# A change to a kernel

A Trainium2 kernel in raw Bass. Each change is traced through the code before it is run; then its result is given, and at the end why.

## The inputs

From the reference program:

~~~python
kernel_name = 'mk_xattn_ffn_d4_seqx_r4_09db22'
~~~

The reference program's inputs, by name, type and shape:

~~~text
x: float32 [4, 512, 256]
ctx_1024: float32 [4, 64, 256]
L0_xattn_Wq: float32 [256, 256]
L0_xattn_bq: float32 [256]
L0_xattn_Wkv: float32 [256, 512]
L0_xattn_bkv: float32 [512]
L0_xattn_Wo: float32 [256, 256]
L0_xattn_bo: float32 [256]
L0_ffn_router_w: float32 [256, 8]
L0_ffn_gate_proj: float32 [8, 256, 704]
L0_ffn_up_proj: float32 [8, 256, 704]
L0_ffn_down_proj: float32 [8, 704, 256]
L1_xattn_fm_w: float32 [16, 16]
L1_xattn_fm_b: float32 [16]
L1_xattn_fc_w: float32 [256, 512]
L1_xattn_fc_b: float32 [256]
L1_ffn_w_ln1: float32 [256]
L1_ffn_w_ln2: float32 [256]
L1_ffn_W_kvd: float32 [256, 64]
L1_ffn_W_qd: float32 [256, 64]
L1_ffn_W_ku: float32 [64, 128]
L1_ffn_W_qu: float32 [64, 128]
L1_ffn_W_vu: float32 [64, 256]
L1_ffn_W_ropeq: float32 [64, 128]
L1_ffn_W_ropek: float32 [256, 128]
L1_ffn_W_o: float32 [256, 256]
L1_ffn_Wg_s: float32 [256, 256]
L1_ffn_Wu_s: float32 [256, 256]
L1_ffn_Wd_s: float32 [256, 256]
L1_ffn_Wg_r: float32 [7, 256, 256]
L1_ffn_Wu_r: float32 [7, 256, 256]
L1_ffn_Wd_r: float32 [7, 256, 256]
L1_ffn_W_router: float32 [256, 7]
L1_ffn_routing_bias: float32 [7]
L2_ffn_w_gate: float32 [704, 256]
L2_ffn_w_up: float32 [704, 256]
L2_ffn_w_down: float32 [256, 704]
L3_xattn_w_q: float32 [256, 256]
L3_xattn_b_q: float32 [256]
L3_xattn_w_k: float32 [256, 256]
L3_xattn_b_k: float32 [256]
L3_xattn_w_v: float32 [256, 256]
L3_xattn_b_v: float32 [256]
L3_xattn_w_o: float32 [256, 256]
L3_xattn_b_o: float32 [256]
L3_ffn_Wg: float32 [256, 8]
L3_ffn_W1: float32 [8, 256, 512]
L3_ffn_W2: float32 [8, 256, 512]
L3_ffn_W3: float32 [8, 512, 256]
~~~

## The kernel

This version passes the check below. Parts that the changes do not touch are left out, as marked.

~~~python
from contextlib import ExitStack
import numpy as np
import concourse.bass as bass
from concourse import mybir
ALU = mybir.AluOpType
ACT = mybir.ActivationFunctionType
F32 = mybir.dt.float32
BF16 = mybir.dt.bfloat16
I32 = mybir.dt.int32
U32 = mybir.dt.uint32
AX_X = mybir.AxisListType.X
P = 128
B, S, D = 4, 512, 256
T = B * S // P
TB = S // P
KC = D // P
L = 64
H, HD = 16, 16
HC = H // KC
SCALE = HD ** -0.5
LAT = 64
HH = HD // 2
NE = 8
TOP = 2
# ... lines 25 to 31 left out
def _constants():
    p = np.arange(P)
    parts = {
# ... lines 35 to 61 left out
def within(n, count):
    return n if isinstance(n, int) else n.with_bounds(min_val=0, max_val=count - 1)
# ... lines 64 to 83 left out
def build(nc, ctx, ins, out):
    def sb(name, shape, dt=F32):
        return ctx.enter_context(nc.sbuf_tensor(name, shape, dt))
    consts = sb("consts", [P, ins["consts"].shape[1]])
    def const(k):
        return consts[:, CONST[k][0]:CONST[k][1]]
# ... lines 90 to 92 left out
    xn = sb("xn", [P, T, D])
# ... lines 94 to 118 left out
    def rows(name, n_in, n_out):
# ... lines 120 to 149 left out
    with ExitStack() as st:
        sem = Semaphores(nc, st, "p")
# ... lines 152 to 155 left out
        with nc.Block() as block:
            n_first = 5 + len(loads)
            @block.sync
            def _(sp):
                sp.dma_start(consts[:], ins["consts"]).then_inc(loaded, 16)
                sp.dma_start(x[:], ins["x"].rearrange("b (t p) d -> p (b t) d", p=P)).then_inc(loaded, 16)
                sp.dma_start(ctx_load[:], ins["ctx_1024"].rearrange("b l d -> (b l) d")
                             .rearrange("(k p) d -> p k d", p=P)).then_inc(loaded, 16)
                sp.dma_start(ctx_tok[:], ins["ctx_1024"].rearrange("b l d -> l b d")).then_inc(loaded, 16)
                sp.dma_start(w.fmb_row[:], ins["L1_xattn_fm_b"].partition_broadcast(P)).then_inc(loaded, 16)
                for dst, src in loads:
                    sp.dma_start(dst, src).then_inc(loaded, 16)
            @block.gpsimd
            def _(pool):
                pool.wait_ge(zeroed, 1)
                for h in range(HC):
                    pool.dma_start(w.fm[h * HD:(h + 1) * HD, h * HD:(h + 1) * HD],
                                   ins["L1_xattn_fm_wT"]).then_inc(diag, 16)
                    pool.dma_start(w.fmb[h * HD:(h + 1) * HD, :],
                                   ins["L1_xattn_fm_b"].rearrange("(p a) -> p a", a=1)).then_inc(diag, 16)
                pool.wait_ge(diag, 32 * HC)
            @block.vector
            def _(dve):
                nc.vector.memset(w.fm[:], 0.0).then_inc(zeroed, 1)
                dve.wait_ge(loaded, 16 * n_first)
                nc.vector.tensor_copy(ident_h[:], ident).then_inc(prep, 1)
                nc.vector.tensor_copy(causal_h[:], const("causal")).then_inc(prep, 1)
                nc.vector.tensor_copy(before_h[:], const("before")).then_inc(prep, 1)
                nc.vector.tensor_copy(ones_h[:], ones).then_inc(prep, 1)
                dve.wait_ge(diag, 32 * HC)
                nc.vector.tensor_scalar(w.fmb_neg[:], w.fmb[:], -1.0, None, ALU.mult).then_inc(prep, 1)
                dve.wait_ge(tr_done, 1)
                nc.vector.tensor_copy(ctxT[:].rearrange("p k b l -> p k (b l)"), tp[:]).then_inc(prep, 1)
                for k in range(KC):
                    nc.vector.tensor_copy(ctxT2[:, k], bcast(tp[:, k, :].rearrange("p (b l) -> p b l", b=B), 2, 2))\
                        .then_inc(prep, 1)
            @block.tensor
            def _(pe):
                pe.wait_ge(loaded, 16 * n_first)
                for t in range(B * L // P):
                    for k in range(KC):
                        last = nc.tensor.transpose(tp[:, k, t * P:(t + 1) * P], ctx_load[:, t, k * P:(k + 1) * P], ident)
                last.then_inc(tr_done, 1)
    def normalise(tag, x, xn, rms_weight=None, router=None, stats=None, stats_of_xn=None):
        with ExitStack() as st:
            sem = Semaphores(nc, st, tag)
            tmp = lambda n, s: st.enter_context(nc.sbuf_tensor(f"{tag}_{n}", s, F32))
            stats_done, step, rooted, xn_ready, turned, copied = (sem(n) for n in (
# ... lines 204 to 208 left out
            with nc.Block() as block:
                @block.vector
                def _(dve):
# ... lines 212 to 216 left out
                    nc.vector.tensor_tensor(dif[:], st6[:, :, 1], st6[:, :, 4], ALU.subtract).then_inc(step, 1)
                    nc.vector.tensor_tensor(m2[:], st6[:, :, 2], st6[:, :, 5], ALU.add).then_inc(step, 1)
                    dve.wait_ge(step, 3)
                    nc.vector.tensor_scalar(mean[:], mean[:], 0.5, None, ALU.mult).then_inc(step, 1)
                    nc.vector.tensor_tensor(dif[:], dif[:], dif[:], ALU.mult).then_inc(step, 1)
                    dve.wait_ge(step, 5)
                    nc.vector.tensor_scalar(dif[:], dif[:], 0.25, None, ALU.mult).then_inc(step, 1)
                    dve.wait_ge(step, 6)
                    nc.vector.scalar_tensor_tensor(var[:], m2[:], 1.0 / D, dif[:], ALU.mult, ALU.add).then_inc(step, 1)
# ... lines 226 to 228 left out
                    else:
                        nc.vector.tensor_tensor(dif[:], mean[:], mean[:], ALU.mult).then_inc(step, 1)
# ... lines 231 to 238 left out
                    for t in range(T):
                        if rms_weight is None:
                            nc.vector.tensor_scalar(xn[:, t, :], x[:, t, :], mean[:, t:t + 1], rstd[:, t:t + 1],
                                                    ALU.subtract, ALU.mult).then_inc(xn_ready, 1)
                        else:
                            nc.vector.scalar_tensor_tensor(xn[:, t, :], x[:, t, :], rstd[:, t:t + 1], rms_weight,
                                                           ALU.mult, ALU.mult).then_inc(xn_ready, 1)
# ... lines 246 to 252 left out
                def _(act):
                    act.preload_act_table(ACT.Sqrt)
                    act.wait_ge(step, 8 if rms_weight is None else 9)
                    nc.scalar.activation(root[:], var[:], ACT.Sqrt).then_inc(rooted, 1)
                    for t in range(T if stats_of_xn is None else 0):
                        act.wait_ge(turned, t + 1)
                        nc.scalar.copy(xnT[:, :, t * P:(t + 1) * P], tp[t % 4][:]).then_inc(copied, 1)
# ... lines 260 to 279 left out
    def cross_attention(tag, wq, wk, wv, wo, bq, bk, bv, bo, features=False):
        SG = 2 if features else 1
        VD = HD * SG
        OC = H * VD // P
        PAIRS = H // 2
        with ExitStack() as st:
            sem = Semaphores(nc, st, tag)
            tmp = lambda n, s: st.enter_context(nc.sbuf_tensor(f"{tag}_{n}", s, F32))
            ps = lambda n, s: st.enter_context(nc.psum_tensor(f"{tag}_{n}", s, F32))
            kd = tmp("kd", [P, B, SG, KC, HC, L])
            vd = tmp("vd", [P, B, PAIRS, 2, VD])
            sc = [ps(f"sc{j}", [P, KC, HC * L]) for j in range(2)]
# ... lines 292 to 294 left out
            tmp_p = lambda n, s: prep.enter_context(nc.sbuf_tensor(f"{tag}_{n}", s, F32))
            kT, vt, vz = tmp_p("kT", [P, SG, KC, B, L]), tmp_p("vt", [P, B, H, VD]), tmp_p("vz", [P, B, D])
            k_made, k_done, k_spread, v_made, v_done, v_exp, v_spread = (sem(n) for n in (
                "kmade", "kdone", "kspread", "vmade", "vdone", "vexp", "vspread"))
            with nc.Block() as block:
# ... lines 300 to 321 left out
                def _(act):
                    if features:
                        act.wait_ge(k_made, 1)
                        for s in range(SG):
                            nc.scalar.activation(kT[:, s].rearrange("p c b l -> p c (b l)"), qb[:], ACT.Exp,
                                                 bias=(w.fmb, w.fmb_neg)[s][:, 0:1], scale=(1.0, -1.0)[s])\
                                .then_inc(k_done, 1)
                        for b in range(B):
                            act.wait_ge(v_done, b + 1)
                            for s in range(SG):
                                nc.scalar.activation(vt[:, b, :, s * HD:(s + 1) * HD],
                                                     vz[:, b, :].rearrange("p (h d) -> p h d", d=HD), ACT.Exp,
                                                     scale=(1.0, -1.0)[s]).then_inc(v_exp, 1)
                @block.gpsimd
                def _(pool):
                    nc.gpsimd.tensor_tensor(x[:], x[:], bcast(bo[:], 1, T), ALU.add)
                @block.vector
                def _(dve):
                    if not features:
                        dve.wait_ge(k_made, 1)
                        for c in range(KC):
                            nc.vector.tensor_scalar(kT[:, 0, c].rearrange("p b l -> p (b l)"), qb[:, c, :],
                                                    bk[:, c:c + 1], SCALE, ALU.add, ALU.mult).then_inc(k_done, 1)
# ... lines 345 to 354 left out
                    dve.wait_ge(k_done, KC)
                    for b in range(B):
                        for s in range(SG):
                            for c in range(KC):
                                key = bcast(kT[:, s, c, b, :], 1, HC)
                                mask = bcast(const("head8"), 2, L)
                                nc.vector.tensor_tensor(kd[:, b, s, c], key, mask, ALU.mult).then_inc(k_spread, 1)
                    if features:
                        dve.wait_ge(k_spread, B * SG * KC)
                        nc.vector.tensor_scalar(kd[:].rearrange("p b s c h l -> p (b s c h l)"),
                                                kd[:].rearrange("p b s c h l -> p (b s c h l)"), D ** -0.5, None,
                                                ALU.mult).then_inc(k_spread, 1)
                        dve.wait_ge(v_exp, SG * B)
                    else:
                        dve.wait_ge(v_done, B)
# ... lines 370 to 374 left out
            qT = tmp("qT", [P, SG, KC, 2 * P])
# ... lines 376 to 379 left out
            q_made, q_done, sc_made, max_done, less_done, exp_done, sum_done, rec_done, pt_made, pt_half, o_made, \
                o_done, ot_made, ot_done, y_made, added = (sem(n) for n in (
                    "q", "qd", "sc", "max", "less", "exp", "sum", "rec", "pt", "ptd", "o", "od", "ot", "otd", "y", "added"))
            PAIR = T // 2
            with nc.Block() as block:
                @block.tensor
                def _(pe):
                    def queries(i):
                        for c in range(KC):
                            if features:
                                last = nc.tensor.matmul(qb[:, c, :], w.fm[:], xnT[:, c, bass.ts(i, 2 * P)], start=True, stop=True)
                            else:
                                for k in range(KC):
                                    last = nc.tensor.matmul(qb[:, c, :], wq[:, k, c * P:(c + 1) * P],
                                                            xnT[:, k, bass.ts(i, 2 * P)], start=(k == 0), stop=(k == KC - 1))
                        last.then_inc(q_made, 1)
                    def scores(i, j, b):
                        pe.wait_ge(q_done, (i + 1) * SG * KC)
# ... lines 398 to 402 left out
                        last.then_inc(sc_made, 1)
# ... lines 404 to 409 left out
                    def turn_probs(t, j):
                        pe.wait_ge(exp_done, t + 1)
# ... lines 412 to 423 left out
                    def values(t, j, b):
# ... lines 425 to 429 left out
                        last.then_inc(o_made, 1)
# ... lines 431 to 447 left out
                    queries(0)
                    scores(0, 0, 0)
                    body(0, first=True)
                    with pe.Fori(1, PAIR - 1) as i:
# ... lines 452 to 456 left out
                def _(act):
                    def queries(i):
                        act.wait_ge(q_made, i + 1)
                        for c in range(KC):
                            for s in range(SG):
                                nc.scalar.activation(qT[:, s, c, :], qb[:, c, :], ACT.Exp if features else ACT.Identity,
                                                     bias=(w.fmb, w.fmb_neg)[s][:, 0:1] if features else bq[:, c:c + 1],
                                                     scale=(1.0, -1.0)[s]).then_inc(q_done, 1)
                    def exponentials(t, j):
                        act.wait_ge(less_done, t + 1)
                        nc.scalar.activation(pr[j][:], pr[j][:], ACT.Exp).then_inc(exp_done, 1)
                    def copy_outputs(t, j):
                        act.wait_ge(ot_made, t + 1)
                        nc.scalar.copy(hoT[:].rearrange("p c q -> p (c q)"), ob[j][:]).then_inc(ot_done, 1)
                    def copy_probs(t, j):
                        for half in range(2):
                            act.wait_ge(pt_made, t * 2 + half + 1)
                            nc.scalar.copy(pT[:, 4 * half:4 * half + 4, :].rearrange("p r q -> p (r q)"), sc[j][:, half, :])\
                                .then_inc(pt_half, 1)
                    def body(i, first=False, last_pair=False):
# ... lines 477 to 480 left out
                        if not last_pair:
                            queries(i + 1)
# ... lines 483 to 488 left out
                    queries(0)
                    exponentials(0, 0)
                    body(0, first=True)
                    with act.Fori(1, PAIR - 1) as i:
# ... lines 493 to 496 left out
                def _(dve):
                    def less_maximum(t, j):
                        s3 = sc[j][:].rearrange("p c (h l) -> p (c h) l", l=L)
                        dve.wait_ge(sc_made, t + 1)
                        nc.vector.tensor_reduce(mx[:], s3, AX_X, ALU.max).then_inc(max_done, 1)
                        dve.wait_ge(max_done, t + 1)
                        nc.vector.tensor_tensor(pr[j][:], s3, bcast(mx[:], 2, L), ALU.subtract).then_inc(less_done, 1)
                    def sums(t, j):
                        dve.wait_ge(exp_done, t + 1)
                        nc.vector.tensor_reduce(sm[:], pr[j][:], AX_X, ALU.add).then_inc(sum_done, 1)
                        dve.wait_ge(sum_done, t + 1)
                        nc.vector.reciprocal(rs[j][:], sm[:]).then_inc(rec_done, 1)
                    def divide(t, j):
                        dve.wait_ge(rec_done, t + 1)
                        dve.wait_ge(o_made, t + 1)
                        nc.vector.tensor_tensor(ho[:], ob[j][:].rearrange("p (h d) -> p h d", d=VD),
                                                bcast(rs[j][:], 2, VD), ALU.mult).then_inc(o_done, 1)
# ... lines 514 to 519 left out
                    def body(i, first=False, last_pair=False):
                        t = i * 2
                        if not first:
                            divide(t - 1, 1)
# ... lines 524 to 526 left out
                        if not first:
                            add(t - 1)
                        divide(t, 0)
                        if not first:
                            statistics(t - 1)
                        sums(t + 1, 1)
                        if not last_pair:
                            less_maximum(t + 2, 0)
                        add(t)
                    less_maximum(0, 0)
                    body(0, first=True)
                    with dve.Fori(1, PAIR - 1) as i:
                        body(i)
                    body(PAIR - 1, last_pair=True)
                    divide(T - 1, 1)
                    statistics(T - 2)
# ... lines 543 to 555 stand in the diff
                @block.gpsimd
                def _(pool):
                    for t in (qa, qr, ka, kx, kr):
                        nc.gpsimd.memset(t[:], 0.0).then_inc(laid, 1)
                    nc.gpsimd.memset(va[:], 1.0).then_inc(laid, 1)
                @block.vector
                def _(dve):
                    heads = lambda m: m.rearrange("p (c h d) -> p c h d", c=KC, d=HH)
                    dve.wait_ge(laid, 6)
                    nc.vector.tensor_copy(qa[:, :, :, 0:HH], heads(w.qu[:]))
                    nc.vector.tensor_copy(qa[:, :, :, HH:HD], heads(w.ropeq[:]))
                    nc.vector.tensor_copy(ka[:, :, :, 0:HH], heads(w.ku[:]))
                    q = HH // 2
                    nc.vector.tensor_scalar(qr[:, :, :, HH:HH + q], heads(w.ropeq[:])[:, :, :, q:HH], -1.0, None, ALU.mult)
                    nc.vector.tensor_copy(qr[:, :, :, HH + q:HD], heads(w.ropeq[:])[:, :, :, 0:q])
                    for k in range(KC):
                        rk = heads(w.ropek[:, k, :])
                        nc.vector.tensor_copy(kx[:, k, :, :, HH:HD], rk)
                        nc.vector.tensor_scalar(kr[:, k, :, :, HH:HH + q], rk[:, :, :, q:HH], -1.0, None, ALU.mult)
                        nc.vector.tensor_copy(kr[:, k, :, :, HH + q:HD], rk[:, :, :, 0:q])
            with ExitStack() as s2:
                sem2 = Semaphores(nc, s2, f"{tag}p")
# ... lines 578 to 585 stand in the diff
                lat_made, lat_done, ka_made, kr_made, qa_made, qr_made, cos_k, sin_k, cos_q, sin_q, k_done, q_done, \
                    v_made, v_done = (sem2(n) for n in ("lat", "latd", "ka", "kr", "qa", "qr", "ck", "sk", "cq", "sq",
                                                        "k", "q", "v", "vd"))
                with nc.Block() as block:
                    @block.tensor
                    def _(pe):
                        for bank_read in (cos_k, sin_k, cos_q, sin_q, v_done):
                            pe.sem_inc(bank_read, 1)
                        with pe.Fori(0, B) as b:
                            tokens = lambda k: xnT[:, k, bass.ts(b, S)]
                            for n, wd in ((0, w.kvd), (1, w.qd)):
                                for k in range(KC):
                                    last = nc.tensor.matmul(lp[n][:], wd[:, k, :], tokens(k), start=(k == 0),
                                                            stop=(k == KC - 1))
                                last.then_inc(lat_made, 1)
                            pe.wait_ge(lat_done, b * 2 + 2)
                            for c in range(KC):
                                flat = lambda m: m.rearrange("p h d -> p (h d)")
                                pe.wait_ge(cos_k, b * KC + c + 1)
                                nc.tensor.matmul(pa[0][:], flat(ka[:, c]), lat[0][:], start=True, stop=False)
                                for k in range(KC):
                                    last = nc.tensor.matmul(pa[0][:], flat(kx[:, k, c]), tokens(k), start=False,
                                                            stop=(k == KC - 1))
                                last.then_inc(ka_made, 1)
                                pe.wait_ge(sin_k, b * KC + c + 1)
                                for k in range(KC):
                                    last = nc.tensor.matmul(pr_[0][:], flat(kr[:, k, c]), tokens(k), start=(k == 0),
                                                            stop=(k == KC - 1))
                                last.then_inc(kr_made, 1)
                                pe.wait_ge(cos_q, b * KC + c + 1)
                                nc.tensor.matmul(pa[1][:], flat(qa[:, c]), lat[1][:], start=True, stop=True)\
                                    .then_inc(qa_made, 1)
                                pe.wait_ge(sin_q, b * KC + c + 1)
                                nc.tensor.matmul(pr_[1][:], flat(qr[:, c]), lat[1][:], start=True, stop=True)\
                                    .then_inc(qr_made, 1)
                            pe.wait_ge(v_done, b + 1)
                            for t in range(TB):
                                last = nc.tensor.matmul(vp[:, t, :], lat[0][:, t * P:(t + 1) * P], w.vu[:],
                                                        start=True, stop=True)
                            last.then_inc(v_made, 1)
                    @block.scalar
                    def _(act):
                        with act.Fori(0, B) as b:
                            for n in range(2):
                                act.wait_ge(lat_made, b * 2 + n + 1)
                                nc.scalar.copy(lat[n][:], lp[n][:]).then_inc(lat_done, 1)
                            act.wait_ge(v_made, b + 1)
                            nc.scalar.copy(va[:, bass.ts(b, TB), :, 0:HD].rearrange("p t h d -> p (t h) d"),
# ... lines 634 to 667 stand in the diff
                sc = [ps2(f"sc{q}", [P, S]) for q in range(TB)]
                tp = [ps2(f"tp{n}", [P, TB, P]) for n in range(3)]
# ... lines 670 to 685 stand in the diff
                                nc.vector.tensor_reduce(nm[:, q:q + 1], sc[q][:, 0:(q + 1) * P], AX_X, ALU.max,
                                                        negate=True).then_inc(max_done, 1)
                        def copy(n):
                            dve.wait_ge(t_made, n * 3 + 2)
                            nc.vector.tensor_copy(pT[:, 4:7, :], tp[1][:, 0:3, :]).then_inc(t_copied, 1)
                        def divide(n):
                            dve.wait_ge(o_made, n + 1)
                            nc.vector.reciprocal(rc[:], ob[:, :, HD]).then_inc(rec_done, 1)
                            dve.wait_ge(rec_done, n + 1)
# ... lines 695 to 712 stand in the diff
                        act.preload_act_table(ACT.Exp)
                        with act.Fori(0, HEADS) as n:
                            for m, q in enumerate(reversed(range(TB))):
                                act.wait_ge(max_done, n * TB + m + 1)
                                nc.scalar.activation(pr[:, q, 0:(q + 1) * P], sc[q][:, 0:(q + 1) * P], ACT.Exp,
                                                     bias=nm[:, q:q + 1]).then_inc(exp_done, 1)
                            for g in (0, 2):
                                act.wait_ge(t_made, n * 3 + g + 1)
                                k = len(GROUPS[g])
                                nc.scalar.copy(pT[:, 4 * g:4 * g + k, :] if g < 2 else pT[:, 7:10, :], tp[g][:, 0:k, :])\
                                    .then_inc(t_copied, 1)
# ... lines 724 to 734 stand in the diff
                            for g, blocks in enumerate(GROUPS):
                                pe.wait_ge(exp_done, n * TB + (1, 2, 4)[g])
                                for q, k in blocks:
                                    last = nc.tensor.transpose(tp[g][:, place[q, k][1], :], pr[:, q, k * P:(k + 1) * P], ident)
                                last.then_inc(t_made, 1)
                        def values(n):
                            pe.wait_ge(t_copied, n * 3 + 3)
                            if positive(n):
                                pe.wait_ge(y_done, n)
                            for q in range(TB):
                                for k in range(q + 1):
                                    g, m = place[q, k]
                                    last = nc.tensor.matmul(ob[:, q, :], pT[:, (0, 4, 7)[g] + m, :],
                                                            va[:, within(n >> 4, B) * TB + k, n & 15, :], start=(k == 0), stop=(k == q))
                            last.then_inc(o_made, 1)
# ... lines 750 to 753 left out
                        with pe.Fori(1, HEADS - 1) as n:
# ... lines 755 to 757 left out
                        turn(HEADS - 1)
                        values(HEADS - 1)
            project_tokens(f"{tag}o", y, w.o1, x)
    def project_tokens(tag, y, wo, x):
        with ExitStack() as st:
            sem = Semaphores(nc, st, tag)
            yT = [st.enter_context(nc.sbuf_tensor(f"{tag}_yT{j}", [P, KC, P], F32)) for j in range(2)]
            tp = [st.enter_context(nc.psum_tensor(f"{tag}_tp{j}", [P, KC, P], F32)) for j in range(2)]
            op = [st.enter_context(nc.psum_tensor(f"{tag}_op{j}", [P, D], F32)) for j in range(2)]
            turned, copied, made, added = sem("turned"), sem("copied"), sem("made"), sem("added")
            with nc.Block() as block:
# ... lines 769 to 788 left out
                def _(act):
                    for t in range(T):
                        act.wait_ge(turned, t + 1)
                        if t >= 2:
                            act.wait_ge(made, t - 1)
                        nc.scalar.copy(yT[t % 2][:], tp[t % 2][:]).then_inc(copied, 1)
                @block.vector
                def _(dve):
                    for t in range(T):
                        dve.wait_ge(made, t + 1)
                        nc.vector.tensor_tensor(x[:, t, :], op[t % 2][:], x[:, t, :], ALU.add).then_inc(added, 1)
                        if t:
                            dve.wait_ge(added, t)
                            nc.vector.bn_stats(st6[:, t - 1, :], x[:, t - 1, :])
                    dve.wait_ge(added, T)
                    nc.vector.bn_stats(st6[:, T - 1, :], x[:, T - 1, :])
    def experts(tag, layer, x, wr, w_gate, w_up, w_down, F, rms_weight=None, shared=False, bias=None, outer=None,
# ... lines 806 to 809 left out
        assert NB % 2 == 1
        with ExitStack() as st:
            tmp = lambda n, s, dt=F32: st.enter_context(nc.sbuf_tensor(f"{tag}_{n}", s, dt))
# ... lines 813 to 816 left out
            with ExitStack() as s2:
                lp = s2.enter_context(nc.psum_tensor(f"{tag}_lp", [P, T, NE], F32))
                normalise(f"{tag}n", x, xn, rms_weight, (lp, wr, E), st6)
# ... lines 820 to 822 left out
            with ExitStack() as s2:
                sem = Semaphores(nc, s2, tag)
                got = s2.enter_context(nc.sbuf_tensor(f"{tag}_got", [P, RING, D], F32))
                shr = s2.enter_context(nc.sbuf_tensor(f"{tag}_shr", [P, T, D], F32)) if shared else None
                used, shr_got = sem("used"), sem("shr")
                if beside is not None:
                    beside.begin(s2)
                with nc.Block() as block:
                    if beside is not None:
                        @block.tensor
                        def _(pe):
                            beside.turn(pe)
                        @block.scalar
                        def _(act):
                            beside.copy(act)
                    @block.gpsimd
                    def _(pool):
                        if beside is not None:
                            beside.clear(pool)
                        for n in range(T * TOP):
                            if n >= RING:
                                pool.wait_ge(used, n - RING + 1 + (1 if shared else 0))
                            pool.indirect_dma_start(got[:, n % RING, :], None, y_slots[0:NB * P, :], bass.IndirectOffsetOnAxis(
                                ap=slot[n % TOP][:, n // TOP:n // TOP + 1], axis=0)).then_inc(rows_got[n % RING], 16)
                    @block.sync
                    def _(sp):
                        if beside is not None:
                            beside.load(sp)
                        if shared:
                            sp.dma_start(shr[:], y_slots[0:NS * P, :].rearrange("(t p) d -> p t d", p=P)).then_inc(shr_got, 16)
                    @block.vector
                    def _(dve):
# ... lines 855 to 859 left out
                        for n in range(T * TOP):
# ... lines 861 to 866 left out
                            nc.vector.scalar_tensor_tensor(into[:, t, :], got[:, n % RING, :], wt[k][:, t:t + 1], into[:, t, :],
                                                           ALU.mult, ALU.add).then_inc(used, 1)
# ... lines 869 to 872 left out
    def route(tag, lp, E, NS, wt, slot, owner, token, bias, x, outer):
        NB = NS + ROUTED
        with ExitStack() as st:
            sem = Semaphores(nc, st, f"{tag}r")
            tmp = lambda n, s, dt=F32: st.enter_context(nc.sbuf_tensor(f"{tag}r_{n}", s, dt))
            ps = lambda n, s: st.enter_context(nc.psum_tensor(f"{tag}r_{n}", s, F32))
# ... lines 879 to 881 left out
            both, base, pick = tmp("both", [P, T, NE], BF16), tmp("base", [P, T, NE]), [tmp(f"pick{k}", [P, T, NE]) for k in range(TOP)]
            sf = [tmp(f"sf{k}", [P, T]) for k in range(TOP)]
            cnt, over, nb, part, first = tmp("cnt", [P, NE]), tmp("over", [P, NE, T]), tmp("nb", [P, NE]), \
# ... lines 885 to 895 left out
            sent, hot, token_made = sem("sent"), sem("hot"), sem("token")
            lg_done, prob_done, max_done, idx_done, step, ranked, counted, weighed = (sem(n) for n in (
                "lgd", "prob", "max", "idx", "step", "rank", "count", "wt"))
            with nc.Block() as block:
# ... lines 900 to 917 left out
                def _(sp):
                    sp.dma_start(x_rows.rearrange("(t p) d -> p t d", p=P), xn[:]).then_inc(sent, 16)
                    sp.wait_ge(sent, 16)
                @block.gpsimd
                def _(pool):
                    if outer is not None:
                        nc.gpsimd.tensor_tensor(outer[:], outer[:], x[:], ALU.add)
                @block.scalar
                def _(act):
                    if bias is not None:
                        act.wait_ge(lg_done, 2)
                        nc.scalar.activation(lg[:, :, 0:E], lb[:, :, 0:E], ACT.Sigmoid).then_inc(prob_done, 1)
                    else:
                        act.wait_ge(weighed, 1)
                        for k in range(TOP):
                            nc.scalar.activation(wt[k][:], diff[:], ACT.Sigmoid, scale=(1.0, -1.0)[k]).then_inc(weighed, 1)
                @block.vector
                def _(dve):
# ... lines 936 to 943 left out
                    for t in range(T):
                        nc.vector.max(m8[:, t, :], lg[:, t, :]).then_inc(max_done, 1)
                    for t in range(T):
                        dve.wait_ge(max_done, t + 1)
# ... lines 948 to 955 left out
                    nc.vector.tensor_tensor(both[:], oh[0][:], oh[1][:], ALU.add).then_inc(step, 1)
                    if bias is None:
                        nc.vector.tensor_tensor(diff[:], m8[:, :, 0], m8[:, :, 1], ALU.subtract).then_inc(weighed, 1)
# ... lines 959 to 968 left out
                    nc.vector.tensor_tensor(over[:], bcast(cnt[:], 2, T), bcast(const("full"), 1, NE), ALU.is_gt).then_inc(step, 1)
# ... lines 970 to 972 left out
                    nc.vector.tensor_tensor(part[:], bcast(nb[:], 1, NE), const("tri8").rearrange("p (e f) -> p e f", e=NE),
                                            ALU.mult).then_inc(step, 1)
                    dve.wait_ge(step, 8)
                    nc.vector.tensor_reduce(first[:], part[:], AX_X, ALU.add).then_inc(step, 1)
# ... lines 977 to 986 left out
                    for k in range(TOP):
                        nc.vector.tensor_tensor(pick[k][:], oh[k][:], base[:], ALU.mult).then_inc(step, 1)
# ... lines 989 to 1035 left out
    def blocks(tag, w_gate, w_up, w_down, F, NB, experts_n, owner, token):
# ... lines 1037 to 1041 left out
        with ExitStack() as st:
            sem = Semaphores(nc, st, f"{tag}b")
            tmp = lambda n, s: st.enter_context(nc.sbuf_tensor(f"{tag}b_{n}", s, F32))
            ps = lambda n, s: st.enter_context(nc.psum_tensor(f"{tag}b_{n}", s, F32))
# ... lines 1046 to 1054 left out
            index_ready = sem("index")
            gu_in, d_in = ([sem(f"{n}{j}") for j in range(2)] for n in ("guin", "din"))
# ... lines 1057 to 1059 left out
            x_turned, x_copied, gate_made, up_made, sg_done, h_done, h_turned, h_copied, y_made, y_copied = (
                sem(n) for n in ("xt", "xc", "gate", "up", "sg", "h", "ht", "hc", "ymade", "yc"))
# ... lines 1062 to 1064 left out
            with nc.Block() as block:
                @block.sync
                def _(sp):
                    def expert(n):
                        return sp.value_load(owner[0:1, bass.ds(n, 1)], min_val=0, max_val=experts_n - 1)
                    def load_gate_up(e, j):
                        sp.dma_start(wg[j][:], w_gate[e].rearrange("(k p) f -> p k f", p=P)).then_inc(gu_in[j], 16)
                        sp.dma_start(wu[j][:], w_up[e].rearrange("(k p) f -> p k f", p=P)).then_inc(gu_in[j], 16)
                    def load_down(e, j):
                        sp.dma_start(wd[j][:, 0:FULL, :],
                                     w_down[e, 0:FULL * P, :].rearrange("(f p) d -> p f d", p=P)).then_inc(d_in[j], 16)
                        if F % P:
                            sp.dma_start(wd[j][0:F % P, FULL, :], w_down[e, FULL * P:F, :]).then_inc(d_in[j], 16)
                    def step(n, j, gate_up=True):
                        if gate_up:
                            e = expert(n + 2)
                            sp.wait_ge(up_made, n + 2)
                            load_gate_up(e, j)
                        e = expert(n + 1)
                        sp.wait_ge(y_made, n + 1)
                        load_down(e, 1 - j)
                    for used in (x_turned, up_made, y_made):
                        sp.sem_inc(used, 1)
# ... lines 1088 to 1238 left out
    def nearest_context(tag):
        with ExitStack() as st:
            sem = Semaphores(nc, st, tag)
            tmp = lambda n, s, dt=F32: st.enter_context(nc.sbuf_tensor(f"{tag}_{n}", s, dt))
            ps = lambda n, s: st.enter_context(nc.psum_tensor(f"{tag}_{n}", s, F32))
# ... lines 1244 to 1260 left out
                def _(pool):
                    nc.gpsimd.tensor_tensor(sqc[:], ctx_tok[:], ctx_tok[:], ALU.mult).then_inc(squared, 1)
# ... lines 1263 to 1343 left out
    def quantise(dve, jobs, done, base):
        J = len(jobs)
        v3 = lambda ap: ap.rearrange("p (b i) -> p b i", i=FP4_BLOCK)
        parts = []
        for dst, src, n, (am, sc, rc, a, mg), result, free in jobs:
# ... lines 1349 to 1352 left out
        for am, sc, rc, a, mg, src, dst, result, free in parts:
            nc.vector.tensor_reduce(am, src, AX_X, ALU.max, apply_absolute_value=True).then_inc(done, 1)
        for j, (am, sc, rc, a, mg, src, dst, result, free) in enumerate(parts):
            after(j, 1)
            nc.vector.tensor_scalar(rc, am, SIXTH_UP, 1e-12, ALU.mult, ALU.max).then_inc(done, 1)
        for am, sc, rc, a, mg, src, dst, result, free in parts:
            nc.vector.tensor_scalar(sc, am, SIXTH, 1e-12, ALU.mult, ALU.max).then_inc(done, 1)
        for j, (am, sc, rc, a, mg, src, dst, result, free) in enumerate(parts):
            after(j, 2)
            nc.vector.reciprocal(rc, rc).then_inc(done, 1)
        for j, (am, sc, rc, a, mg, src, dst, result, free) in enumerate(parts):
            after(j, 4)
            nc.vector.tensor_tensor(v3(a), src, bcast(rc, 2, FP4_BLOCK), ALU.mult).then_inc(done, 1)
        for j, (am, sc, rc, a, mg, src, dst, result, free) in enumerate(parts):
            after(j, 5)
            nc.vector.tensor_scalar(mg.bitcast(U32), a.bitcast(U32), EXPONENT, None, ALU.bitwise_and).then_inc(done, 1)
        for j, (am, sc, rc, a, mg, src, dst, result, free) in enumerate(parts):
            after(j, 6)
            nc.vector.tensor_scalar(mg, mg, 1.0, HALVES_OF_ONE, ALU.max, ALU.mult).then_inc(done, 1)
        for j, (am, sc, rc, a, mg, src, dst, result, free) in enumerate(parts):
            after(j, 7)
            nc.vector.tensor_tensor(a, a, mg, ALU.add).then_inc(done, 1)
        for j, (am, sc, rc, a, mg, src, dst, result, free) in enumerate(parts):
            after(j, 8)
            nc.vector.tensor_tensor(a, a, mg, ALU.subtract).then_inc(done, 1)
        for j, (am, sc, rc, a, mg, src, dst, result, free) in enumerate(parts):
# ... lines 1379 to 1384 left out
    class Fp4Weights:
# ... lines 1386 to 1390 left out
        def begin(self, st):
            sem = Semaphores(nc, st, self.tag)
# ... lines 1393 to 1440 left out
        def copy(self, act):
            for n, (m, parts, dst) in enumerate(self.jobs):
                act.wait_ge(self.turned, n + 1)
                nc.scalar.copy(dst, self.tp[n % 2][0:dst.shape[0], 0:dst.shape[1]]).then_inc(self.copied, 1)
    def fp4_feed_forward(tag, F, weights):
# ... lines 1446 to 1448 left out
        with ExitStack() as st:
            sem = Semaphores(nc, st, tag)
            tmp = lambda n, s: st.enter_context(nc.sbuf_tensor(f"{tag}_{n}", s, F32))
            ps = lambda n, s: st.enter_context(nc.psum_tensor(f"{tag}_{n}", s, F32))
# ... lines 1453 to 1594 left out
    with ExitStack() as st:
        stored = st.enter_context(nc.semaphore("stored"))
        with nc.Block() as block:
            @block.sync
            def _(sp):
                sp.dma_start(out.rearrange("b (t p) d -> p (b t) d", p=P), x[:]).then_inc(stored, 16)
                sp.wait_ge(stored, 16)
# ... lines 1602 to 1627 left out
~~~

## The check

Each version is built for the chip and then run in the instruction-level simulator with its race detector on. The run must end, and the outputs must be finite and agree with the reference within bounds. A version can fail by a data race, a semaphore race, a deadlock, NaN or inf, wrong values, a read of memory that it has not written, or a refusal by the build. The simulator fills memory that was never written with NaN and refuses most reads of bytes that still belong to an earlier tile. The race detector takes semaphore waits and drains, with what follows from them, as order. Queue order serves between TensorE's matmuls and transposes, except in the row-tile case below; on another engine it does not order a compute instruction's write after an earlier compute instruction's read, whatever the distance. It also counts as data races, when nothing orders them, two engines on one PSUM bank and 32-partition quadrant, reads included; two matmuls from different row tiles of one tiling mode into one bank and quadrant; and two Pool instructions in which different Q7 cores both read or both write the same 16 partitions, the cores being counted from each operand's start partition. A wait on an engine's compute instruction covers its earlier compute instructions. Most reads of SBUF or PSUM bytes last written under another tensor's name are refused, padding included.

## Change 1, to the kernel above

~~~diff
--- before.py
+++ after.py
@@ -543,13 +543,24 @@
                     add(T - 1)
                     statistics(T - 1)
     def latent_attention(tag, x):
+        PARTS = 3
+        Q_PARTS, K_PARTS = (0, 0, 1, 1, 0, 2, 1, 2), (0, 1, 0, 1, 2, 0, 2, 1)
+        assert len(Q_PARTS) * HD == P
         with ExitStack() as st:
             sem = Semaphores(nc, st, tag)
             tmp = lambda n, s: st.enter_context(nc.sbuf_tensor(f"{tag}_{n}", s, F32))
             ps = lambda n, s: st.enter_context(nc.psum_tensor(f"{tag}_{n}", s, F32))
             qa, qr, ka = (tmp(n, [LAT, KC, HC, HD]) for n in ("qa", "qr", "ka"))
             kx, kr = (tmp(n, [P, KC, KC, HC, HD]) for n in ("kx", "kr"))
-            qT, kT = tmp("qT", [P, B, KC, S]), tmp("kT", [P, B, KC, S])
+            stack = [st.enter_context(nc.sbuf_tensor(f"{tag}_stack_{n}", [P, 2 * HC, S], BF16)) for n in "kq"]
+            parts = nc.dram_tensor(f"{tag}_parts", [2, PARTS, B * KC, HC, HD, S], BF16, kind="Internal").ap()
+            stack_in = sem("stack_in")
+            STACKED = 16 * 2 * len(Q_PARTS)
+            def load_stacks(sp, o):
+                for n, order in enumerate((K_PARTS, Q_PARTS)):
+                    for g, part in enumerate(order):
+                        sp.dma_start(stack[n][g * HD:(g + 1) * HD, (o % 2) * HC:(o % 2 + 1) * HC, :],
+                                     parts[n, part, o].rearrange("h d s -> d h s")).then_inc(stack_in, 16)
             va = tmp("va", [P, T, H, HD + 1])
             laid = sem("laid")
             with nc.Block() as block:
@@ -578,8 +589,12 @@
                 ps2 = lambda n, s: s2.enter_context(nc.psum_tensor(f"{tag}p_{n}", s, F32))
                 tmp2 = lambda n, s: s2.enter_context(nc.sbuf_tensor(f"{tag}p_{n}", s, F32))
                 lat = [tmp2(f"lat{n}", [LAT, S]) for n in range(2)]
-                t1 = [tmp2(f"t1{n}", [P, S]) for n in range(2)]
-                t2 = [tmp2(f"t2{n}", [P, S]) for n in range(2)]
+                room = [xn[:, n * S // D:(n + 1) * S // D, :].rearrange("p t d -> p (t d)") for n in range(8)]
+                t1, t2, whole, rest = room[0:2], room[2:4], room[4:6], room[6:8]
+                split = [s2.enter_context(nc.sbuf_tensor(f"{tag}p_split{n}", [P, 2, PARTS, S], BF16)) for n in range(2)]
+                split_step = sem2("split_step")
+                split_done = [sem2(f"split_{n}") for n in "kq"]
+                stored = [[sem2(f"stored_{n}{j}") for j in range(2)] for n in "kq"]
                 lp = [ps2(f"lp{n}", [LAT, S]) for n in range(2)]
                 pa, pr_ = [ps2(f"pa{n}", [P, S]) for n in range(2)], [ps2(f"pr{n}", [P, S]) for n in range(2)]
                 vp = ps2("vp", [P, TB, D])
@@ -634,34 +649,77 @@
                                            vp[:].rearrange("p t (h d) -> p (t h) d", d=HD)).then_inc(v_done, 1)
                     @block.vector
                     def _(dve):
-                        for summed in (k_done, q_done):
-                            dve.sem_inc(summed, 1)
-                        with dve.Fori(0, B * KC) as o:
+                        for free in (k_done, q_done, *split_done):
+                            dve.sem_inc(free, 1)
+                        def rotate(o):
                             dve.wait_ge(ka_made, o + 1)
                             dve.wait_ge(k_done, o + 1)
-                            nc.vector.tensor_tensor(t1[0][:], pa[0][:], const("cos"), ALU.mult).then_inc(cos_k, 1)
+                            nc.vector.tensor_tensor(t1[0], pa[0][:], const("cos"), ALU.mult).then_inc(cos_k, 1)
                             dve.wait_ge(kr_made, o + 1)
-                            nc.vector.tensor_tensor(t2[0][:], pr_[0][:], const("sin"), ALU.mult).then_inc(sin_k, 1)
+                            nc.vector.tensor_tensor(t2[0], pr_[0][:], const("sin"), ALU.mult).then_inc(sin_k, 1)
                             dve.wait_ge(qa_made, o + 1)
                             dve.wait_ge(q_done, o + 1)
-                            nc.vector.tensor_tensor(t1[1][:], pa[1][:], const("cos"), ALU.mult).then_inc(cos_q, 1)
+                            nc.vector.tensor_tensor(t1[1], pa[1][:], const("cos"), ALU.mult).then_inc(cos_q, 1)
                             dve.wait_ge(qr_made, o + 1)
-                            nc.vector.tensor_tensor(t2[1][:], pr_[1][:], const("sin"), ALU.mult).then_inc(sin_q, 1)
+                            nc.vector.tensor_tensor(t2[1], pr_[1][:], const("sin"), ALU.mult).then_inc(sin_q, 1)
+                        def split_parts(i, j):
+                            o = i * 2 + j
+                            part = lambda n, k: split[n][:, j, k, :]
+                            for n in range(2):
+                                dve.wait_ge((k_done, q_done)[n], o + 2)
+                                dve.wait_ge(stored[n][j], 16 * (i + 1))
+                                nc.vector.tensor_scalar(part(n, 0), whole[n], (1.0, SCALE)[n], None, ALU.mult)\
+                                    .then_inc(split_step, 1)
+                            for n in range(2):
+                                dve.wait_ge(split_step, o * 6 + 1 + n)
+                                nc.vector.scalar_tensor_tensor(rest[n], whole[n], (1.0, SCALE)[n], part(n, 0),
+                                                               ALU.mult, ALU.subtract).then_inc(split_step, 1)
+                            for n in range(2):
+                                dve.wait_ge(split_step, o * 6 + 3 + n)
+                                nc.vector.tensor_copy(part(n, 1), rest[n]).then_inc(split_step, 1)
+                            for n in range(2):
+                                dve.wait_ge(split_step, o * 6 + 5 + n)
+                                nc.vector.tensor_tensor(part(n, 2), rest[n], part(n, 1), ALU.subtract)\
+                                    .then_inc(split_done[n], 1)
+                        rotate(0)
+                        with dve.Fori(0, B * KC // 2 - 1) as i:
+                            for j in range(2):
+                                rotate(i * 2 + j + 1)
+                                split_parts(i, j)
+                        rotate(B * KC - 1)
+                        for j in range(2):
+                            split_parts(B * KC // 2 - 1, j)
                     @block.gpsimd
                     def _(pool):
                         with pool.Fori(0, B * KC) as o:
-                            pool.wait_ge(sin_k, o + 2)
-                            nc.gpsimd.tensor_tensor(kT[:].rearrange("p b c s -> p (b c) s")[:, o, :], t1[0][:], t2[0][:],
-                                                    ALU.add).then_inc(k_done, 1)
-                            pool.wait_ge(sin_q, o + 2)
-                            nc.gpsimd.tensor_tensor(qT[:].rearrange("p b c s -> p (b c) s")[:, o, :], t1[1][:], t2[1][:],
-                                                    ALU.add).then_inc(q_done, 1)
+                            for n, (both, done) in enumerate(((sin_k, k_done), (sin_q, q_done))):
+                                pool.wait_ge(both, o + 2)
+                                pool.wait_ge(split_done[n], o + 1)
+                                nc.gpsimd.tensor_tensor(whole[n], t1[n], t2[n], ALU.add).then_inc(done, 1)
+                    @block.sync
+                    def _(sp):
+                        for n in range(2):
+                            for j in range(2):
+                                sp.sem_inc(stored[n][j], 16)
+                        rows = parts.rearrange("n t o h d s -> n o (h d) t s")
+                        for o in range(B * KC):
+                            for n in range(2):
+                                sp.wait_ge(split_done[n], o + 2)
+                                sp.dma_start(rows[n, o], split[n][:, o % 2, :, :]).then_inc(stored[n][o % 2], 16)
+                            if o in (1, 2):
+                                for n in range(2):
+                                    sp.wait_ge(stored[n][1 - o % 2], 32)
+                                if o == 2:
+                                    sp.wait_ge(stack_in, STACKED)
+                                load_stacks(sp, o - 1)
+                        for n in range(2):
+                            for j in range(2):
+                                sp.wait_ge(stored[n][j], 16 * (B * KC // 2 + 1))
             y = xn
             with ExitStack() as s2:
                 sem2 = Semaphores(nc, s2, f"{tag}a")
                 ps2 = lambda n, s: s2.enter_context(nc.psum_tensor(f"{tag}a_{n}", s, F32))
                 tmp2 = lambda n, s: s2.enter_context(nc.sbuf_tensor(f"{tag}a_{n}", s, F32))
-                qm = tmp2("qm", [P, S])
                 pr = tmp2("pr", [P, TB, S])
                 nm, rc = tmp2("nm", [P, TB]), tmp2("rc", [P, TB])
                 pT = tmp2("pT", [P, 12, P])
@@ -670,16 +728,18 @@
                 ob = ps2("ob", [P, TB, HD + 1])
                 GROUPS = [[(3, k) for k in range(4)], [(2, k) for k in range(3)], [(1, 0), (1, 1), (0, 0)]]
                 place = {qk: (n, m) for n, g in enumerate(GROUPS) for m, qk in enumerate(g)}
-                q_masked, sc_made, max_done, exp_done, t_made, t_copied, o_made, rec_done, y_done = (sem2(n) for n in (
-                    "qm", "sc", "max", "exp", "t", "tc", "o", "rec", "y"))
-                hs = const("head8")
+                sc_made, max_done, exp_done, t_made, t_copied, o_made, rec_done, y_done = (sem2(n) for n in (
+                    "sc", "max", "exp", "t", "tc", "o", "rec", "y"))
                 HEADS = B * H
                 with nc.Block() as block:
+                    @block.sync
+                    def _(sp):
+                        for o in range(2, B * KC):
+                            sp.wait_ge(sc_made, (o - 1) * HC * TB)
+                            sp.wait_ge(stack_in, o * STACKED)
+                            load_stacks(sp, o)
                     @block.vector
                     def _(dve):
-                        def queries(n):
-                            nc.vector.tensor_scalar(qm[:], qT[:].rearrange("p b c s -> p (b c) s")[:, within(n >> 3, B * KC), :],
-                                                    hs[:, bass.ds(n & 7, 1)], SCALE, ALU.mult, ALU.mult).then_inc(q_masked, 1)
                         def maxima(n):
                             for m, q in enumerate(reversed(range(TB))):
                                 dve.wait_ge(sc_made, n * TB + m + 1)
@@ -695,18 +755,12 @@
                             nc.vector.tensor_tensor(
                                 y[:, bass.ts(within(n >> 4, B), TB), :].rearrange("p t (h d) -> p t h d", d=HD)[:, :, n & 15, :],
                                 ob[:, :, 0:HD], bcast(rc[:], 2, HD), ALU.mult).then_inc(y_done, 1)
-                        queries(0)
                         maxima(0)
-                        queries(1)
                         copy(0)
-                        with dve.Fori(1, HEADS - 1) as n:
+                        with dve.Fori(1, HEADS) as n:
                             maxima(n)
-                            queries(n + 1)
                             divide(n - 1)
                             copy(n)
-                        maxima(HEADS - 1)
-                        divide(HEADS - 2)
-                        copy(HEADS - 1)
                         divide(HEADS - 1)
                     @block.scalar
                     def _(act):
@@ -724,11 +778,12 @@
                     @block.tensor
                     def _(pe):
                         def scores(n):
-                            pe.wait_ge(q_masked, n + 1)
+                            pe.wait_ge(stack_in, STACKED)
+                            pe.wait_ge(stack_in, (n >> 3) * STACKED + STACKED)
+                            of_head = lambda m: stack[m][:, n & 15, :]
                             for q in reversed(range(TB)):
-                                nc.tensor.matmul(sc[q][:, 0:(q + 1) * P], qm[:, q * P:(q + 1) * P],
-                                                 kT[:].rearrange("p b c s -> p (b c) s")[:, within(n >> 3, B * KC), 0:(q + 1) * P],
-                                                 start=True, stop=False)
+                                nc.tensor.matmul(sc[q][:, 0:(q + 1) * P], of_head(1)[:, q * P:(q + 1) * P],
+                                                 of_head(0)[:, 0:(q + 1) * P], start=True, stop=False)
                                 nc.tensor.matmul(sc[q][:, q * P:(q + 1) * P], ident_h[:], causal_h[:], start=False,
                                                  stop=True).then_inc(sc_made, 1)
                         def turn(n):
~~~

### Trace

1. Hunks in order.
 - Setup: `qT`, `kT` go. Two bf16 `stack` tensors [128, 16, 512], DRAM `parts` [2, 3, 8, 8, 16, 512], semaphore `stack_in`, `STACKED` = 16·2·8 = 256 and `load_stacks` come in.
 - Prep tensors: `t1`, `t2`, `whole`, `rest` become views of `xn`. `split[n]` [128, 2, 3, 512] bf16, `split_step`, `split_done`, `stored` are new.
 - Prep DVE: `rotate`, `split_parts`. Pool: adds into `whole`. Sync: stores to `parts` and loads 0 and 1.
 - Attention: `qm`, `q_masked`, `queries` go; a sync block loads o = 2..7; the DVE loop becomes `Fori(1, HEADS)`.
 - PE `scores`: waits on `stack_in` and multiplies the stacks.

2. Space. Outer tensors: 2·16 KiB out, 2·16·512·2 = 32 KiB in. Prep: `t1`, `t2` (8 KiB) out, `split` (2·2·3·512·2 = 12 KiB) in; with `lat` (4 KiB) this is 16 KiB. The old attention phase held `qm` 2 + `pr` 8 + `pT` 6 = 16 KiB plus small tensors over the same outer set, so the peak does not rise.

3. Is `xn` free? `room[n]` takes rows t = 2n, 2n+1, so eight rooms cover T = 16 exactly, each 512 columns. The PE in this block reads `xnT`, never `xn`. Each view is written before it is read: `t1`, `t2` by `rotate`, `whole` by Pool, `rest` by `scalar_tensor_tensor`. The later `y = xn` is another block under the same name, and 64 heads of 16 columns over four token tiles rewrite all of it.

4. Rotation counts. All starting increments come from `pe.sem_inc` or `dve.sem_inc`. `rotate(0)` raises `sin_k` to 2; Pool trip 0 waits `sin_k` >= 2 and `split_done[0]` >= 1, and brings `k_done` to 2. `rotate(1)` waits `k_done` >= 2, so `t1[0]` is rewritten after Pool read it. `split_parts(0,0)` waits 2 and raises `split_done` to 2. Pool trip 1 needs `sin_k` 3 and `split_done` 2, both present. Middle: `rotate(4)` needs `k_done` 5, from Pool trip 3, which needs `split_done` 4 from split 2; the loop order is rotate 3, split 2, rotate 4, so it is there. End: the loop does rotates 1..6 and splits 0..5. `rotate(7)` needs `k_done` 8: Pool trip 6 needs `sin_k` 8 and `split_done` 7, present. Split 6 gives 8, Pool trip 7 gives `k_done` 9, split 7 waits 9. No cycle.

5. Does the splitting have same-engine hazards? Six `split_step` increments per split: 1 and 2 for part 0, 3 and 4 for `rest`, 5 and 6 for part 1. Waits are `o * 6 + 1 + n`, `+ 3 + n`, `+ 5 + n`: each producer is covered. Queue order does not protect the next overwrite of `rest[n]` against the last `tensor_tensor` reading it. But the next split first waits `k_done` or `q_done` >= o+2, Pool's increment follows `pool.wait_ge(split_done[n], o + 1)`, and that reader carries `split_done[n]`. The chain closes it. The same wait keeps Pool from overwriting `whole[n]` under its readers.

6. `split[n][:, j]` against its store. `stored[n][j]` starts at 16. Split i waits 16(i+1): i = 0 takes the initial 16; i = 1 takes 32, the full store of trip j. The next store on that semaphore comes after this split, so completions of two stores cannot mix. Sync waits `split_done` >= o+2, which is the initial 1 plus o+1 splits. The final wait is 16·5 = 80 = 16 + 4·16. The Trainium skill's DMA page asks that a DMA semaphore be 0 at first DMA use; here it is 16. That is a real blemish against the advice, yet the shown waits still need each full count, and sync increments before its own DMAs. No printed line rejects it; it stays a residual risk.

7. Layout. `rows[n, o]` is [(h d) = 128, 3, 512], matching `split[n][:, o % 2, :, :]`; the PE output partition is also `h d`. A load reads [8, 16, 512] turned to `d h s` and writes partitions 16g..16g+15, eight heads, 512. Dim 0 alone carries partitions, and the last dim is contiguous.

8. Load order. At o = 1 sync waits `stored[n][0]` >= 32, so parts 0 have landed. At o = 2 it waits `stored[n][1]` >= 32 and `stack_in` >= 256, then issues load 1. Load 1 may still fly past the block, but `stack_in` and `stack` live in the outer `st`. In attention, o = 2 waits `stack_in` >= 512 and `sc_made` >= 32, i.e. heads 0..7 read half 0. o = 7 waits `sc_made` >= 192, heads 0..47, which includes o = 5's heads 40..47. Increments of different loads never overlap. DRAM reads for o >= 2 follow the 80 waits.

9. PE waits. Head 0 needs 256; head 8 needs 512; head 63 needs 7·256+256 = 2048, the total. Head n uses slot `n & 15` = (o%2)·8 + (n & 7), matching the load. `stack[1]` is q scaled by 0.25, `stack[0]` is k. Both operands are bf16 with K = 128, legal, as is the bf16 causal matmul in the same group.

10. Values. The part pairs are 00, 01, 10, 11, 02, 20, 12, 21: only 22 is missing, about 2^-32 relative. Sixteen dims times eight pairs make the 128-row contraction, which no longer needs a head mask.

11. Did `q_masked` order something? It told PE that `maxima(n-1)` had read `sc`, but never that the exponentials had. `turn(n)` waits `exp_done` to n·4+4, and each exponential waits `max_done`, so a turn before the next scores covers both readers. PE lines 750–757 are left out; since the old wait could not cover the ACT reads, passing code needed turn first there. `nm` is rewritten after `sc_made`, behind the same turn. `rc` is rewritten after `o_made`, and `values` waited `y_done`. On DVE, `maxima(n)`, `divide(n-1)`, `copy(n)` for n = 1..63 and a last `divide(63)` give each call once; PE's `values(n)` needs exactly `copy(n)` and `divide(n-1)`.

12. Weighing. No fault is established. The riskiest new access is load o over the stack half heads still read, closed by `sp.wait_ge(sc_made, (o - 1) * HC * TB)`; second is the `rest` overwrite, closed by the Pool chain. Residual doubt lies in the non-zero DMA semaphore start and the unseen PE lines. The forecast is that the version passes.

Verdict before the run: it passes the check (chance of passing: 84 in 100).

### Result

The version passed the check.

## Why change 1 passed

A near version failed with a semaphore race:

~~~text
SemaphoreRace: SP (I-3845) waits for semaphore $241 l1p_storedk >= 48, which can be met by SP (I-3837) (incremented it to 48) and also by SP (I-3841) (incremented it to 64): on hardware the wait may pass after either.
~~~

From that version to this one:

~~~diff
--- before.py
+++ after.py
@@ -555,5 +555,5 @@
             stack = [st.enter_context(nc.sbuf_tensor(f"{tag}_stack_{n}", [P, 2 * HC, S], BF16)) for n in "kq"]
             parts = nc.dram_tensor(f"{tag}_parts", [2, PARTS, B * KC, HC, HD, S], BF16, kind="Internal").ap()
-            stack_in = st.enter_context(nc.semaphore(f"{tag}_stack_in"))
+            stack_in = sem("stack_in")
             STACKED = 16 * 2 * len(Q_PARTS)
             def load_stacks(sp, o):
@@ -594,5 +594,6 @@
                 split = [s2.enter_context(nc.sbuf_tensor(f"{tag}p_split{n}", [P, 2, PARTS, S], BF16)) for n in range(2)]
                 split_step = sem2("split_step")
-                split_done, stored = ([sem2(f"{n}{k}") for k in "kq"] for n in ("split", "stored"))
+                split_done = [sem2(f"split_{n}") for n in "kq"]
+                stored = [[sem2(f"stored_{n}{j}") for j in range(2)] for n in "kq"]
                 lp = [ps2(f"lp{n}", [LAT, S]) for n in range(2)]
                 pa, pr_ = [ps2(f"pa{n}", [P, S]) for n in range(2)], [ps2(f"pr{n}", [P, S]) for n in range(2)]
@@ -662,9 +663,10 @@
                             dve.wait_ge(qr_made, o + 1)
                             nc.vector.tensor_tensor(t2[1], pr_[1][:], const("sin"), ALU.mult).then_inc(sin_q, 1)
-                        def split_parts(o):
-                            part = lambda n, k: split[n][:, o & 1, k, :]
+                        def split_parts(i, j):
+                            o = i * 2 + j
+                            part = lambda n, k: split[n][:, j, k, :]
                             for n in range(2):
                                 dve.wait_ge((k_done, q_done)[n], o + 2)
-                                dve.wait_ge(stored[n], 16 * (o + 1))
+                                dve.wait_ge(stored[n][j], 16 * (i + 1))
                                 nc.vector.tensor_scalar(part(n, 0), whole[n], (1.0, SCALE)[n], None, ALU.mult)\
                                     .then_inc(split_step, 1)
@@ -681,8 +683,11 @@
                                     .then_inc(split_done[n], 1)
                         rotate(0)
-                        with dve.Fori(1, B * KC) as o:
-                            rotate(o)
-                            split_parts(o - 1)
-                        split_parts(B * KC - 1)
+                        with dve.Fori(0, B * KC // 2 - 1) as i:
+                            for j in range(2):
+                                rotate(i * 2 + j + 1)
+                                split_parts(i, j)
+                        rotate(B * KC - 1)
+                        for j in range(2):
+                            split_parts(B * KC // 2 - 1, j)
                     @block.gpsimd
                     def _(pool):
@@ -695,16 +700,20 @@
                     def _(sp):
                         for n in range(2):
-                            sp.sem_inc(stored[n], 32)
+                            for j in range(2):
+                                sp.sem_inc(stored[n][j], 16)
                         rows = parts.rearrange("n t o h d s -> n o (h d) t s")
                         for o in range(B * KC):
                             for n in range(2):
                                 sp.wait_ge(split_done[n], o + 2)
-                                sp.dma_start(rows[n, o], split[n][:, o % 2, :, :]).then_inc(stored[n], 16)
+                                sp.dma_start(rows[n, o], split[n][:, o % 2, :, :]).then_inc(stored[n][o % 2], 16)
                             if o in (1, 2):
                                 for n in range(2):
-                                    sp.wait_ge(stored[n], 16 * (o + 2))
+                                    sp.wait_ge(stored[n][1 - o % 2], 32)
+                                if o == 2:
+                                    sp.wait_ge(stack_in, STACKED)
                                 load_stacks(sp, o - 1)
                         for n in range(2):
-                            sp.wait_ge(stored[n], 16 * (B * KC + 2))
+                            for j in range(2):
+                                sp.wait_ge(stored[n][j], 16 * (B * KC // 2 + 1))
             y = xn
             with ExitStack() as s2:
@@ -728,4 +737,5 @@
                         for o in range(2, B * KC):
                             sp.wait_ge(sc_made, (o - 1) * HC * TB)
+                            sp.wait_ge(stack_in, o * STACKED)
                             load_stacks(sp, o)
                     @block.vector
~~~

The place most exposed is the semaphore that counts the stores of the split parts. Two stores for the same n can be in flight, one per half of `split[n]`. In the near version both raised one `stored[n]`, which started at 32, and sync waited for `16 * (o + 2)`. At o = 1 that is 48. The message names l1p_storedk >= 48, met by I-3837 (to 48) and also by I-3841 (to 64). Those are likely the stores of o = 0 and o = 1, since one increment of 16 from 32 gives 48 and the next gives 64. The Trainium skill's DMA page gives the rule: two DMAs in flight on one semaphore can fill the count before the earlier one has landed, so each in-flight slot needs its own.

This version has `stored[n][o % 2]`. The next store on one of these is issued only after `split_done[n]` >= o+2, and that split first passed `dve.wait_ge(stored[n][j], 16 * (i + 1))`, so the previous store of that half is complete. At o = 1 sync waits `stored[n][1 - o % 2]` >= 32, which only the store of o = 0 can meet. For `stack_in`, `sp.wait_ge(stack_in, STACKED)` and `sp.wait_ge(stack_in, o * STACKED)` keep the loads' counts apart in the same way.

The trace in hindsight. The forecast was right. Step 6 decided it, "completions of two stores cannot mix", with step 8 for the loads. One sentence is too wide if read for the whole block. Step 4: "All starting increments come from `pe.sem_inc` or `dve.sem_inc`" holds for the rotation counts of that step, but the stores' start of 16 comes from `sp.sem_inc(stored[n][j], 16)`, as step 6 uses. Step 9: "Head 0 needs 256; head 8 needs 512; head 63 needs 7·256+256 = 2048" recounts correctly, since eight loads of 256 give 2048, so it stands. Step 11 leans on lines 750–757, left out, and on an inference from the passing code. The simulator's pass settles the non-zero start of `stored` for the checker only; the skill page's advice of 0 at first DMA use remains, not run on a chip.

To carry over. When a change keeps several DMAs in flight and waits for a particular one, check that each in-flight slot has its own semaphore or that a wait for the full earlier count precedes the next issue.
